# A change to a kernel

A Trainium2 kernel in raw Bass for eight cores. Each change is traced through the code before it is run; then its result is given, and at the end why.

## The inputs

From the reference program:

~~~python
kernel_name = 'mk_prb_d2_jaxref_r8_879a21'
~~~

The reference program's inputs, by name, type and shape, before any split over the cores:

~~~text
L0_attn_inputs: float32 [4, 512, 512]
L0_attn_conv_w: float32 [3, 512, 384]
L0_attn_conv_b: float32 [384]
L0_attn_wq: float32 [128, 16, 64]
L0_attn_bq: float32 [16, 64]
L0_attn_wk: float32 [128, 16, 64]
L0_attn_bk: float32 [16, 64]
L0_attn_wv: float32 [128, 16, 64]
L0_attn_bv: float32 [16, 64]
L0_attn_wo: float32 [16, 64, 128]
L0_attn_bo: float32 [128]
L0_attn_proj_w: float32 [128, 512]
L0_attn_proj_b: float32 [512]
L0_ffn_W_base: float32 [512, 512]
L0_ffn_b_base: float32 [512]
L0_ffn_W_router: float32 [8, 512]
L0_ffn_A_stack: float32 [8, 16, 512]
L0_ffn_B_stack: float32 [8, 512, 16]
L1_attn_wq: float32 [512, 512]
L1_attn_bq: float32 [512]
L1_attn_wk: float32 [512, 512]
L1_attn_bk: float32 [512]
L1_attn_wv: float32 [512, 512]
L1_attn_bv: float32 [512]
L1_attn_wl: float32 [512, 512]
L1_attn_bl: float32 [512]
L1_ffn_qweight_gu: uint32 [64, 2752]
L1_ffn_qzeros_gu: uint32 [4, 344]
L1_ffn_scales_gu: float32 [4, 2752]
L1_ffn_g_idx_gu: int32 [512]
L1_ffn_qweight_down: uint32 [172, 512]
L1_ffn_qzeros_down: uint32 [10, 64]
L1_ffn_scales_down: float32 [10, 512]
L1_ffn_g_idx_down: int32 [1376]
~~~

## The kernel

This version passes the check below. Parts that the changes do not touch are left out, as marked.

~~~python
import math
from contextlib import ExitStack
import concourse.bass as bass
from concourse import mybir
F32 = mybir.dt.float32
BF16 = mybir.dt.bfloat16
U32 = mybir.dt.uint32
U16 = mybir.dt.uint16
U8 = mybir.dt.uint8
I32 = mybir.dt.int32
ALU = mybir.AluOpType
ACT = mybir.ActivationFunctionType
AX_X = mybir.AxisListType.X
P = 128
CORES = 8
BATCH, SEQ, D = 4, 512, 512
L = BATCH * SEQ // CORES
HALVES = SEQ // L
NT = L // P
KD = D // P
EPS = 1e-5
TAPS = 3
LC = L + TAPS - 1
NTC = -(-LC // P)
W = 128
H0, DH0 = 16, 64
HG = 4
NHG = H0 // HG
NBLK = L // P
STEPS = NHG * NBLK
NPAIR = H0 * DH0 // P
# ... lines 32 to 39 left out
R_WK = R_WQ + H0 * DH0
R_WV = R_WK + H0 * DH0
R_AR = R_WV + H0 * DH0
R_BASE = R_AR + KD * AR
R_WO = R_BASE + KD * D
R_PROJ = R_WO + NPAIR * W
# ... lines 46 to 59 left out
NG = P // TPG
NCH = NT
# ... lines 62 to 65 left out
FT = -(-INTER // P)
NPACK = 8
G_GU, G_D = D // P, INTER // P
GU_COLS = 2 * FT * P
GU_ROW = GU_COLS + GU_COLS // NPACK
D_ROW = D + D // NPACK
N_INDEX = KD + FT
C_SHIFT, C_LOW, C_ONES, N_CONTROL = N_INDEX, N_INDEX + 1, N_INDEX + 2, N_INDEX + 3
B_CONV, B_Q, B_K, B_V, B_O, B_Q1, B_K1 = 0, 3, 11, 19, 27, 28, 32
N_BF = 36
def spread(ap, n):
    return ap.unsqueeze(2).broadcast_to([ap.shape[0], ap.shape[1], n])
# ... lines 78 to 105 left out
            offset += self.bytes_of(shape, dt)
        return made
def layer0(nc, ctx, at, ps, x, w_conv_in, w_rest_in, bias_f, proj_b, base_b, ident, ident_bf, causal, iota8,
           w1_in, gu_packed_in, d_packed_in, gu_table, d_table, index_in, keep):
    x1, idf, w_conv, xin, w1, gu, idx, w1_loaded, w, dpk, sh, bf = (keep[n] for n in "x1 idf w_conv xin w1 gu idx w1_loaded w_rest dpk sh bf".split())
    def sem(name):
        return ctx.enter_context(nc.semaphore(name))
# ... lines 113 to 119 stand in the diff
    idb = sb("idb", [P, P], BF16)
    io8 = sb("io8", [P, NT * NE])
    gf = sb("gf", [P, N_INDEX])
    gn = sb("gn", [P, N_INDEX])
    mx = sb("mx", [P, 3, HG])
    nmx = sb("nmx", [P, 3, HG])
    sums = sb("sums", [P, 3, HG])
    rsum = sb("rsum", [P, 3, HG])
    stats = sb("stats", [P, NTC, 6])
    mv = sb("mv", [P, NTC, 2])
    veps = sb("veps", [P, NTC])
    rstd = sb("rstd", [P, NTC])
    mhalf = sb("mhalf", [P, NTC])
    rmx = sb("rmx", [P, NT])
    rp = sb("rp", [P, NT, NE])
    rs = sb("rs", [P, NT])
    top = sb("top", [P, NT, 8])
    topi = sb("topi", [P, NT, 8], U32)
    topf = sb("topf", [P, NT, 8])
    wsel = sb("wsel", [P, NT, 2])
    eq = sb("eq", [P, 2, NT, NE])
    comb = sb("comb", [P, NT, NE])
    MM, SC, PT, AV, BASE = 0, 2, 4, 5, 6
    CONV = (MM, MM + 1, BASE)
    XT = SC
    carry = carrier_of(nc, ctx, "carrier")
    const_in, brow_in, ident_in, index_loaded = (sem(n) for n in "const_in brow_in ident_in index_loaded".split())
# ... lines 147 to 155 stand in the diff
    st_done, ve_ready, rstd_ready, xn_ready = sem("st_done"), sem("ve_ready"), sem("rstd_ready"), sem("xn_ready")
# ... lines 157 to 163 stand in the diff
    av_done, o_ready, wo_done = sem("av_done"), sem("o_ready"), sem("wo_done")
    hT_full, hT_ready, a_ready = sem("hT_full"), sem("hT_ready"), sem("a_ready")
    res_ready, base_full, x1_ready, st1_done = sem("res_ready"), keep["base_full"], sem("x1_ready"), keep["st1_done"]
    N_CONST = 4
    S_ROUTER = (1, 2, 3, 4, 5, 6)
# ... lines 169 to 177 stand in the diff
    AHEAD = 2
    gi, shift_gu, low, ones = sh[:, 0:N_INDEX], *(sh[:, n:n + 1].bitcast(U32) for n in (C_SHIFT, C_LOW, C_ONES))
    def gu_turned(dve, k):
        z = gu[:, k, GU_COLS:GU_ROW].bitcast(U32)
        dve.wait_ge(gu_in[k], 16)
        dve.tensor_scalar(z, z, ones, None, ALU.bitwise_xor).then_inc(gu_z_turned, 1)
    def gu_split(dve, k):
        zv = gu[:, k, GU_COLS:GU_ROW].bitcast(U32).rearrange("p (b n) -> p b n", b=2 * FT)
        halves = zt[:, k % 2, :].rearrange("p (b h n) -> p b h n", b=2 * FT, h=2)
        dve.wait_ge(gu_z_turned, k + 1)
        if k >= 2:
            dve.wait_ge(gu_sum, k - 1)
        dve.tensor_scalar(halves[:, :, 0, :], zv, low, None, ALU.bitwise_and).then_inc(gu_z_split, 1)
        dve.tensor_scalar(halves[:, :, 1, :], zv, 4, low, ALU.logical_shift_right, ALU.bitwise_and).then_inc(gu_z_split, 1)
    def gu_summed(dve, k):
        dve.wait_ge(gu_nib, k + 1)
        dve.wait_ge(gu_z_split, 2 * k + 2)
        v = pk[:, k, :].bitcast(U16)
        dve.tensor_tensor(v, v, zt[:, k % 2, :].bitcast(U16), ALU.add).then_inc(gu_sum, 1)
    def gu_scaled(dve, k, half):
        c = slice(half * GU_COLS // 2, (half + 1) * GU_COLS // 2)
        dve.wait_ge(gu_sum, k + 1)
        v = gu[:, k, c]
        dve.scalar_tensor_tensor(v, pk[:, k, :].bitcast(U8)[:, c], 16.0, v, ALU.subtract, ALU.mult).then_inc(gu_made, 1)
    keep["gu_steps"] = (gu_turned, gu_split, gu_summed, gu_scaled)
    def mm_bank(use, hg=0):
        n = {"q": 3 * hg + (hg > 0), "k": 3 * hg + 1 + (hg > 0), "v": 3 * hg + 2 + (hg > 0), "ar": 3, "hT": 3 * NHG + 1, "wo": 3 * NHG + 2}[use]
        return MM + n % 2
# ... lines 206 to 219 stand in the diff
        sp.dma_start(io8[:], iota8).then_inc(const_in, 16)
        def rest(n):
            c = slice(*REST_LOADS[n])
            sp.dma_start(w[:, c], w_rest_in[:, c]).then_inc(rest_in[n], 16)
        for n in range(3):
            rest(n)
        rest(3)
# ... lines 227 to 233 stand in the diff
            sp.dma_start(w1[:, c], w1_in[:, c]).then_inc(w1_loaded[n], 16)
        sp.dma_start(x1[:], x[1:1 + L, :].rearrange("(t p) d -> p t d", p=P)).then_inc(res_in, 16)
        sp.dma_start(brow[:], bass.AP(proj_b.tensor, 0, [[0, P], [1, D]])).then_inc(brow_in, 16)
        sp.dma_start(brow2[:], bass.AP(base_b.tensor, 0, [[0, P], [1, D]])).then_inc(brow_in, 16)
        sp.dma_start(dpk[:].rearrange("p n c -> p (n c)"), d_packed_in).then_inc(keep["dpk_in"], 16)
    def on_pool(pool):
        def gather(k):
            pool.indirect_dma_start(gu[:, k, :], None, gu_table, bass.IndirectOffsetOnAxis(idx[:, k:k + 1], 0)).then_inc(gu_in[k], 16)
# ... lines 242 to 254 stand in the diff
            pv = prob[:, s % 3, :].rearrange("p (h k) -> p h k", h=HG)
            pool.tensor_tensor(pv, pv, spread(rsum[:, s % 3, :], P), ALU.mult).then_inc(prob_ready, 1)
            if s == S_RESIDUAL:
                pool.wait_ge(brow_in, 32)
                pool.tensor_tensor(brow[:], brow[:], brow2[:], ALU.add).then_inc(brow_ready, 1)
                pool.wait_ge(brow_ready, 1)
                pool.wait_ge(res_in, 16)
            if S_RESIDUAL <= s < S_RESIDUAL + NT:
                t = s - S_RESIDUAL
                pool.tensor_tensor(x1[:, t, :], x1[:, t, :], brow[:], ALU.add).then_inc(res_ready, 1)
        pool.wait_ge(v_full, NHG)
# ... lines 266 to 268 left out
        for n in range(D_FIRST, D_SECOND):
            pool.indirect_dma_start(keep["d"][:, n, :], None, d_table, bass.IndirectOffsetOnAxis(idx[:, KD + n:KD + n + 1], 0)).then_inc(keep["d_in"][n], 16)
    def on_act(act):
        def bias(col, r=slice(0, P)):
            return bf[r, col:col + 1]
        def queries(hg):
            act.wait_ge(q_full, hg + 1)
# ... lines 276 to 287 stand in the diff
                act.wait_ge(tr_full, s - 2)
            for h in range(HG):
                e = act.activation(prob[:, s % 3, h * P:(h + 1) * P], ps[:, SC + s % 2, h * P:(h + 1) * P], ACT.Exp,
                                   bias=nmx[:, s % 3, h:h + 1], scale=DH0 ** -0.5, accum_out=sums[:, s % 3, h:h + 1])
            e.then_inc(exp_done, 1)
        def outputs(hg):
            act.wait_ge(av_done, NBLK * (hg + 1))
            for hp in range(2):
                act.activation(o[:, 2 * hg + hp, :], ps[:, AV, hp * L:(hp + 1) * L], ACT.Identity,
                               bias=bias(B_V + 2 * hg + hp)).then_inc(o_ready, 1)
        for k in range(0, KD, 2):
            act.wait_ge(xt_done, k + 1)
            act.activation(xT[:, k, :], ps[:, XT + k, 0:LC], ACT.Copy).then_inc(xT_act, 1)
        act.wait_ge(const_in, 16 * N_CONST)
# ... lines 302 to 320 stand in the diff
                act.wait_ge(router_chain, 2)
                act.activation(rp[:], rp[:], ACT.Exp).then_inc(router_exp, 1)
            if s == STEPS:
                act.wait_ge(hT_full, 1)
                act.activation(hT[:], ps[:, mm_bank("hT"), 0:L], ACT.Copy).then_inc(hT_ready, 1)
        act.wait_ge(wo_done, 1)
        act.activation(a[:], ps[:, mm_bank("wo"), 0:L], ACT.Identity, bias=bias(B_O)).then_inc(a_ready, 1)
    def on_dve(dve):
        def norm():
# ... lines 330 to 332 left out
            dve.wait_ge(zeroed, 1)
# ... lines 334 to 338 left out
            dve.tensor_scalar(veps[:], mv[:, :, 1], EPS, None, ALU.add).then_inc(ve_ready, 1)
            dve.wait_ge(rstd_ready, 1)
            for t in range(NTC):
                v = xin[0:tile_rows(t), t, :]
                dve.tensor_scalar(v, v, mv[0:tile_rows(t), t, 0:1], rstd[0:tile_rows(t), t:t + 1], ALU.subtract, ALU.mult).then_inc(xn_ready, 1)
        def indices():
            def step(n, ins):
                ins.then_inc(index_chain, 1)
                dve.wait_ge(index_chain, n)
            dve.wait_ge(index_loaded, 16)
            step(1, dve.tensor_copy(gf[:], gi))
            parts = ((slice(0, KD), G_GU), (slice(KD, KD + FT), G_D))
            for c, g in parts:
                e = dve.tensor_scalar(gn[:, c], gf[:, c], 0.0, float(g), ALU.is_lt, ALU.mult)
            step(2, e)
            step(3, dve.tensor_tensor(gf[:], gf[:], gn[:], ALU.add))
            for c, g in parts:
# ... lines 356 to 371 stand in the diff
            dve.tensor_copy(vh[:, :, hg * n:(hg + 1) * n], ps[:, mm_bank("v", hg), :].rearrange("p (b n) -> p b n", b=NBLK)).then_inc(v_ready, 1)
        def chain(n, ins):
            ins.then_inc(router_chain, 1)
            dve.wait_ge(router_chain, n)
        def router_shift():
            dve.wait_ge(har_ready, 1)
            chain(1, dve.tensor_reduce(rmx[:], har[:, :, ER:AR], AX_X, ALU.max))
            chain(2, dve.tensor_tensor(rp[:], har[:, :, ER:AR], spread(rmx[:], NE), ALU.subtract))
        def router_probs():
            dve.wait_ge(router_exp, 1)
            chain(3, dve.tensor_reduce(rs[:], rp[:], AX_X, ALU.add))
            chain(4, dve.reciprocal(rs[:], rs[:]))
            chain(5, dve.tensor_tensor(rp[:], rp[:], spread(rs[:], NE), ALU.mult))
# ... lines 385 to 393 left out
        def router_share():
            dve.tensor_tensor(rs[:], top[:, :, 0], top[:, :, 1], ALU.add)
            chain(8, dve.tensor_copy(topf[:], topi[:]))
            chain(9, dve.reciprocal(rs[:], rs[:]))
            chain(10, dve.tensor_tensor(wsel[:], top[:, :, 0:2], spread(rs[:], 2), ALU.mult))
        def router_combine():
            iov = io8[:].rearrange("p (t e) -> p t e", t=NT)
            for j in range(2):
                e = dve.tensor_tensor(eq[:, j, :, :], iov, spread(topf[:, :, j], NE), ALU.is_equal)
            chain(11, e)
            for j in range(2):
                e = dve.tensor_tensor(eq[:, j, :, :], eq[:, j, :, :], spread(wsel[:, :, j], NE), ALU.mult)
            chain(12, e)
            chain(R_STEPS, dve.tensor_tensor(comb[:], eq[:, 0, :, :], eq[:, 1, :, :], ALU.add))
        def router_weigh():
            for t in range(NT):
                hv = har[:, t, 0:ER].rearrange("p (e r) -> p e r", e=NE)
                dve.scalar_tensor_tensor(hv, hv, LORA_SCALE, spread(comb[:, t, :], RANK), ALU.mult, ALU.mult).then_inc(comb_ready, 1)
        ROUTER = (router_shift, router_probs, router_top, router_share, router_combine, router_weigh)
        def maxes(s):
            dve.wait_ge(sc_full, s + 1)
            dve.tensor_reduce(mx[:, s % 3, :], ps[:, SC + s % 2, :].rearrange("p (h k) -> p h k", h=HG), AX_X, ALU.max).then_inc(mx_ready, 1)
            dve.wait_ge(mx_ready, s + 1)
            if s >= 3:
                dve.wait_ge(exp_done, s - 2)
            dve.tensor_scalar(nmx[:, s % 3, :], mx[:, s % 3, :], -DH0 ** -0.5, None, ALU.mult).then_inc(nmx_ready, 1)
        def recips(s):
            dve.wait_ge(exp_done, s + 1)
            if s >= 3:
                dve.wait_ge(prob_ready, s - 2)
            dve.reciprocal(rsum[:, s % 3, :], sums[:, s % 3, :]).then_inc(rsum_ready, 1)
        def probT_copy(s):
            dve.wait_ge(tr_full, s + 1)
# ... lines 427 to 447 stand in the diff
                probT_copy(s - 2)
            if s % NBLK == 1 and s // NBLK + AHEAD < NHG:
                values(s // NBLK + AHEAD)
# ... lines 451 to 457 stand in the diff
                gu_summed(dve, S_PREPARED[s])
            if s in S_SCALED:
                gu_scaled(dve, *S_SCALED[s])
        for t in range(NT):
            dve.wait_ge(base_full, t + 1)
            dve.wait_ge(res_ready, NT)
            dve.tensor_tensor(x1[:, t, :], ps[:, BASE + t, :], x1[:, t, :], ALU.add).then_inc(x1_ready, 1)
# ... lines 465 to 470 left out
            dve.tensor_scalar(keep["veps1"][:, t:t + 1], keep["mv1"][:, t, 1:2], EPS, None, ALU.add).then_inc(keep["ve1_ready"], 1)
    def on_pe(pe):
# ... lines 473 to 479 left out
        def convolution():
            for j in range(TAPS):
                for k in range(KD):
# ... lines 483 to 489 left out
                    for m in range(3):
                        last = pe.matmul(ps[:, CONV[m], 0:L], w_conv[:, c + m * W:c + (m + 1) * W], xT[:, k, j:j + L], start=first, stop=end)
                        if end:
                            last.then_inc(conv_full, 1)
        def project_q(hg):
            if hg == 0:
                pe.wait_ge(conv_ready, 1)
                pe.wait_ge(rest_in[0], 16)
# ... lines 498 to 505 stand in the diff
            last.then_inc(q_full, 1)
        def project_k(hg):
            if hg == 0:
                pe.wait_ge(conv_ready, 2)
                pe.wait_ge(rest_in[1], 16)
            elif hg == 1:
                pe.wait_ge(har_ready, 1)
            else:
                pe.wait_ge(v_ready, hg)
            for hp in range(2):
                c = R_WK + (2 * hg + hp) * P
                last = pe.matmul(ps[:, mm_bank("k", hg), hp * L:(hp + 1) * L], w[:, c:c + P], conv[:, 1, :], start=True, stop=True)
            last.then_inc(k_full, 1)
        def project_v(hg):
            pe.wait_ge(q_ready, 2 * hg + 2)
            if hg == 0:
                pe.wait_ge(conv_ready, 3)
                pe.wait_ge(rest_in[2], 16)
            n = HG * DH0
            for b in range(NBLK):
                last = pe.matmul(ps[:, mm_bank("v", hg), b * n:(b + 1) * n], conv[:, 2, b * P:(b + 1) * P],
                                 w[:, R_WV + hg * n:R_WV + (hg + 1) * n], start=True, stop=True)
            last.then_inc(v_full, 1)
# ... lines 529 to 536 stand in the diff
                    last = pe.matmul(ps[:, mm_bank("ar"), t * AR:(t + 1) * AR], xT[:, k, tokens(t)], w[:, R_AR + k * AR:R_AR + (k + 1) * AR],
                                     start=(k == 0), stop=(k == KD - 1))
            last.then_inc(ar_full, 1)
        def base(t):
            pe.wait_ge(rest_in[4], 16)
            for k in range(KD):
                last = pe.matmul(ps[:, BASE + t, :], xT[:, k, tokens(t)], w[:, R_BASE + k * D:R_BASE + (k + 1) * D], start=(k == 0), stop=False, skip_group_check=True)
            if t == NT - 1:
                last.then_inc(base_read, 1)
        def scores(s):
# ... lines 547 to 561 stand in the diff
            if s >= 1:
                pe.wait_ge(probT_ready, s)
            for h in range(HG):
                last = pe.transpose(ps[:, PT, h * P:(h + 1) * P], prob[:, s % 3, h * P:(h + 1) * P], idf[:])
            last.then_inc(tr_full, 1)
        def weighted(s):
            hg, b = s // NBLK, s % NBLK
            pe.wait_ge(probT_ready, s + 1)
            if b == 0:
                pe.wait_ge(v_ready, hg + 1)
                if hg > 0:
                    pe.wait_ge(o_ready, 2 * hg)
            for h in range(HG):
                r, c = DH0 * (h % 2), h // 2 * L + b * P
                last = pe.matmul(ps[r:r + DH0, AV, c:c + P], vh[:, b, (hg * HG + h) * DH0:(hg * HG + h + 1) * DH0],
                                 probT[:, s % 2, h * P:(h + 1) * P], start=True, stop=True, skip_group_check=True)
            last.then_inc(av_done, 1)
        def out_proj(hg):
            pe.wait_ge(o_ready, 2 * hg + 2)
            if hg == 0:
                pe.wait_ge(v_ready, NHG)
                pe.wait_ge(rest_in[5], 16)
            for hp in range(2):
                n = 2 * hg + hp
                last = pe.matmul(ps[:, mm_bank("wo"), 0:L], w[:, R_WO + n * W:R_WO + (n + 1) * W], o[:, n, :], start=(n == 0), stop=(n == NPAIR - 1), skip_group_check=True)
            if hg == NHG - 1:
# ... lines 588 to 595 stand in the diff
        pe.wait_ge(ident_in, 16)
        transposes_in()
        convolution()
        project_q(0)
        project_k(0)
        project_v(0)
        project_ar()
        project_q(1)
        project_k(1)
        project_v(1)
        pe.wait_ge(const_in, 16 * N_CONST)
        for s in range(STEPS + 3):
            if s < STEPS:
                scores(s)
            if s % NBLK == 0 and s // NBLK + AHEAD < NHG:
                project_q(s // NBLK + AHEAD)
                project_k(s // NBLK + AHEAD)
            if s % NBLK == 1 and s // NBLK + AHEAD < NHG:
                project_v(s // NBLK + AHEAD)
            if s in S_BASE:
                base(S_BASE.index(s))
            if s == STEPS:
                adapters_turned()
                out_proj(0)
                out_proj(1)
            if s == STEPS + 1:
                out_proj(2)
            if 2 <= s < STEPS + 2:
                transposes(s - 2)
            if 3 <= s:
                weighted(s - 3)
        pe.wait_ge(hT_ready, 1)
        pe.wait_ge(rest_in[6], 16)
        for t in range(NT):
            pe.matmul(ps[:, BASE + t, :], hT[:, t * P:(t + 1) * P], w[:, R_B:R_B + D], start=False, stop=False, skip_group_check=True)
        out_proj(NHG - 1)
        pe.wait_ge(a_ready, 1)
        for t in range(NT):
            pe.matmul(ps[:, BASE + t, :], a[:, t * P:(t + 1) * P], w[:, R_PROJ:R_PROJ + D], start=False, stop=True, skip_group_check=True).then_inc(base_full, 1)
    return on_sync, on_pool, on_act, on_dve, on_pe
def layer1(nc, ctx, at, ps, bias_f, bv1, d_table, qk_dram, out, keep):
    x1, idf, w1, gu, d, idx, mv, w1_loaded, dpk, sh, bf = (keep[n] for n in "x1 idf w1 gu d idx mv1 w1_loaded dpk sh bf".split())
    def sem(name):
        return ctx.enter_context(nc.semaphore(name))
    sb = at.small
# ... lines 641 to 644 left out
    th, gs, h = at.row(at.w1 + 2 * third, (("th", [P, 2, L], F32), ("gs", [P, 2, L], F32), ("h", [P, NH, L], F32)))
    vb, xT, xn, qb, kb, vp3, qk3 = at.row(at.stage, (
        ("vb", [P, NCH, NG, 2, TPG, 2, DH1], BF16), ("xT1", [P, KD, L], F32), ("xn1", [P, NT, D], F32),
        ("qb", [KS, H1, L], BF16), ("kb", [KS, H1, L], BF16), ("vp3", [P, NCH, NG, 3, DH1], BF16), ("qk3", [P, NQK, 3, L], BF16)))
# ... lines 649 to 652 left out
    rf = at("rf", [P, 2, L], F32, at.rest + 4 * FT * D_ROW)
    bvb = at("bvb", [P, D], F32, at.stage + STAGE - 4 * D)
    mx, sm, rs = at.row(at.stage + 32768 + 4096, (("mx1", [P, NCH, NG], F32), ("sm1", [P, NCH, NG], F32), ("rs1", [P, NCH, NG], F32)))
    veps = keep["veps1"]
    rstd = sb("rstd1", [P, NT])
    mhalf = sb("mhalf1", [P, NT])
    MM, ACC, SC, OUT = 0, 2, 4, 6
    TR, XT = SC, SC
    carry = carrier_of(nc, ctx, "carrier1")
    const_in, qk_in, out_out = sem("const1_in"), sem("qk_in"), sem("out_out")
    qk_out = [sem("q_out"), sem("k_out")]
# ... lines 664 to 669 left out
    s_ = {n: sem(n) for n in names.split()}
# ... lines 671 to 675 left out
    shift, low, ones = (sh[:, n:n + 1].bitcast(U32) for n in (C_SHIFT, C_LOW, C_ONES))
# ... lines 677 to 679 left out
    def on_sync(sp):
        sp.dma_start(bvb[:], bass.AP(bv1.tensor, 0, [[0, P], [1, D]])).then_inc(const_in, 16)
        for u in range(NQK):
            sp.wait_ge(s_["lo_ready"], u + 1)
            sp.dma_start(qk_dram[u // NQ, u % NQ].rearrange("w p t -> p w t"), qk3[:, u, :, :]).then_inc(qk_out[u // NQ], 16)
            if u % NQ == NQ - 1:
                n, dst, parts = ((0, qb, QPARTS), (1, kb, KPARTS))[u // NQ]
                sp.wait_ge(qk_out[n], 16 * NQ)
                for place, part in enumerate(parts):
                    src = bass.AP(qk_dram.tensor, (n * NQ * 3 + part) * P * L, [[HPT * L, DH1], [3 * P * L, NQ], [1, HPT * L]])
                    own = dst[place:KS:len(parts), :, :].rearrange("p (u h) t -> p u (h t)", h=HPT)
                    sp.dma_start(own, src).then_inc(qk_in, 16)
        for t in range(NT):
            sp.wait_ge(s_["y_done"], t + 1)
            sp.dma_start(out[t * P:(t + 1) * P, :], x1[:, t, :]).then_inc(out_out, 16)
        sp.wait_ge(out_out, 16 * NT)
    def on_pool(pool):
# ... lines 697 to 707 left out
        def normalise(c):
            pool.wait_ge(s_["rs_ready"], c + 1)
            pool.tensor_tensor(S[:, c, :, :], S[:, c, :, :], spread(rs[:, c, :], H1), ALU.mult).then_inc(s_["p_ready"], 1)
# ... lines 711 to 713 left out
        def context(c):
            pool.wait_ge(s_["ct_ready"], c + 1)
            v = x1[:, c, :].rearrange("p (h d) -> p h d", d=DH1)
            pool.tensor_tensor(v, v, ct[:, 0, :, :].rearrange("p d h -> p h d"), ALU.add).then_inc(s_["x1c_ready"], 1)
# ... lines 718 to 725 left out
        for u in range(NQK):
            last_qk(u)
            g = slice(u % NQ * (NG // NQ), (u % NQ + 1) * (NG // NQ))
# ... lines 729 to 732 left out
        after = {3: (normalise, 0), 4: (normalise, 1), 5: (last_part, 0), 6: (last_part, 1), 9: (context, 0), 10: (context, 1)}
        for f, c in ((normalise, 0), (normalise, 1), (last_part, 0), (last_part, 1), (context, 0), (context, 1)):
            f(c)
    def on_act(act):
        def qk_parts(u):
            act.wait_ge(s_["qk_full"], u + 1)
            act.activation(qk3[:, u, 0, :], ps[:, MM + u % 2, 0:L], ACT.Identity, bias=bf[:, B_Q1 + u:B_Q1 + u + 1]).then_inc(s_["hi_ready"], 1)
# ... lines 740 to 747 left out
        def place_l(c):
            act.wait_ge(s_["vl_ready"], c + 1)
            act.wait_ge(s_["zeroed1"], NQK)
            for q in range(TPG):
                r = slice(32 * q, 32 * q + 32)
                last = act.activation(vb[r, c, :, 1, q, 0, :], vp3[r, c, :, 2, :], ACT.Copy)
            last.then_inc(s_["v_l_placed"], 1)
        def exps(c):
            act.wait_ge(s_["sub_ready"], 2 * c + 2)
            v = S[:, c, :, :].rearrange("p g t -> p (g t)")
            act.activation(v, v, ACT.Exp, scale=DH1 ** -0.5).then_inc(s_["exp_ready"], 1)
# ... lines 759 to 772 left out
        def gate_tanh(m):
# ... lines 774 to 776 left out
            act.activation(th[:, m % 2, :], ps[:, MM + m % 2, 0:L], ACT.Tanh, scale=0.5).then_inc(s_["th_done"], 1)
        for k in range(0, KD, 2):
            act.wait_ge(s_["xt_done1"], k + 1)
            act.activation(by_place(xT[:, k, :]), by_token(ps[:, XT + k, 0:L]), ACT.Copy).then_inc(s_["xT_act1"], 1)
# ... lines 781 to 788 left out
        at = {3: ((exps, 0),), 4: ((exps, 1),), 5: ((prob_hi, 0), (prob_mid, 0)), 6: ((prob_hi, 1), (prob_mid, 1)), 7: ((o_copy, 0),), 8: ((o_copy, 1),)}
# ... lines 790 to 794 left out
    def on_dve(dve):
        def norm():
            for t in range(NT):
                dve.wait_ge(s_["rstd_ready1"], t + 1)
                dve.tensor_scalar(xn[:, t, :].rearrange("p (b r) -> p b r", b=NPACK), x1[:, t, :].rearrange("p (r b) -> p b r", b=NPACK),
                                  mv[:, t, 0:1], rstd[:, t:t + 1], ALU.subtract, ALU.mult).then_inc(s_["xn_ready1"], 1)
        def rest(u):
# ... lines 802 to 804 left out
            dve.scalar_tensor_tensor(rf[:, u % 2, :], ps[:, MM + u % 2, 0:L], bf[:, B_Q1 + u:B_Q1 + u + 1], qk3[:, u, 0, :], ALU.add, ALU.subtract).then_inc(s_["r_ready"], 1)
        def value_rows(c):
            dve.wait_ge(const_in, 16)
            dve.wait_ge(s_["v_full1"], c + 1)
            dve.tensor_tensor(yf[:, c, :], ps[:, MM + c % 2, :], bvb[:], ALU.add).then_inc(s_["y_ready"], 1)
            dve.wait_ge(s_["y_ready"], c + 1)
            dve.transpose(vT[:, c, :], yf[:, c, :]).then_inc(s_["vT_ready"], 1)
        def place_hm(c):
            dve.wait_ge(s_["vm_ready"], c + 1)
            dve.wait_ge(s_["zeroed1"], NQK)
            for q in range(TPG):
                r = slice(32 * q, 32 * q + 32)
                last = dve.tensor_copy(vb[r, c, :, 0, q, :, :], vp3[r, c, :, 0:2, :])
            last.then_inc(s_["v_hm_placed"], 1)
        def max_sub(c):
            dve.wait_ge(s_["sc_full1"], c + 1)
            for hf in range(2):
                g = slice(hf * HB, (hf + 1) * HB)
                v = ps[:, SC + hf, :].rearrange("p (g t) -> p g t", t=H1)
                dve.tensor_reduce(mx[:, c, g], v, AX_X, ALU.max).then_inc(s_["mx_ready1"], 1)
            for hf in range(2):
                g = slice(hf * HB, (hf + 1) * HB)
                v = ps[:, SC + hf, :].rearrange("p (g t) -> p g t", t=H1)
                dve.wait_ge(s_["mx_ready1"], 2 * c + 2)
                dve.tensor_tensor(S[:, c, g, :], v, spread(mx[:, c, g], H1), ALU.subtract).then_inc(s_["sub_ready"], 1)
        def sums(c):
            dve.wait_ge(s_["exp_ready"], c + 1)
            dve.tensor_reduce(sm[:, c, :], S[:, c, :, :], AX_X, ALU.add).then_inc(s_["sum_ready"], 1)
# ... lines 833 to 840 left out
        def fold(c):
# ... lines 842 to 844 left out
            for hf in range(2):
                v = ps[:, TR + hf, :].rearrange("p (n w d) -> p n d w", w=2, d=DH1)
                dve.tensor_reduce(cx[:, hf * HB:(hf + 1) * HB, :], v, AX_X, ALU.add).then_inc(s_["cx_ready"], 1)
# ... lines 848 to 851 left out
        def d_nibbles():
            dve.wait_ge(keep["dpk_in"], 16)
            v = dpk[:].rearrange("p n c -> p (n c)")
            dve.tensor_scalar(v, v, shift, low, ALU.logical_shift_right, ALU.bitwise_and).then_inc(s_["d_nib"], 1)
        def d_prepared():
            for n in range(FT):
                dve.wait_ge(d_in[n], 16)
            z, half = d[:, :, D:D_ROW].bitcast(U32), D // NPACK
# ... lines 860 to 862 left out
            dve.tensor_scalar(dzt[:, :, 0:half], z, low, None, ALU.bitwise_and).then_inc(s_["d_z_split"], 1)
            dve.tensor_scalar(dzt[:, :, half:2 * half], z, 4, low, ALU.logical_shift_right, ALU.bitwise_and).then_inc(s_["d_z_split"], 1)
# ... lines 865 to 867 left out
            dve.tensor_tensor(v, v, dzt[:].rearrange("p n c -> p (n c)").bitcast(U16), ALU.add).then_inc(s_["d_sum"], 1)
        def d_scaled(n):
            dve.wait_ge(s_["d_sum"], 1)
            v = d[:, n, 0:D]
            dve.scalar_tensor_tensor(v, dpk[:, n, :].bitcast(U8), 16.0, v, ALU.subtract, ALU.mult).then_inc(s_["d_made"], 1)
        def gated(m):
            b = m % 2
            dve.wait_ge(s_["th_done"], m + 1)
            dve.scalar_tensor_tensor(gs[:, b, :], th[:, b, :], 1.0, ps[:, MM + b, 0:L], ALU.add, ALU.mult).then_inc(s_["gs_done"], 1)
# ... lines 877 to 879 left out
            dve.tensor_tensor(by_token(h[:, m % NH, :]), by_place(gs[:, b, :]), by_place(ps[:, MM + b, L:2 * L]), ALU.mult).then_inc(s_["h_ready"], 1)
        norm()
        for k in range(1, KD, 2):
            dve.wait_ge(s_["xt_done1"], k + 1)
            dve.tensor_copy(by_place(xT[:, k, :]), by_token(ps[:, XT + k, 0:L])).then_inc(s_["xT_dve1"], 1)
# ... lines 885 to 899 left out
        before = {3: ((max_sub, 0),), 4: ((sums, 0), (max_sub, 1)), 5: ((turn, 0), (sums, 1), (prob_rest, 0)), 6: ((turn, 1), (prob_rest, 1))}
        after = {8: ((fold, 0),), 9: ((fold, 1),)}
# ... lines 902 to 910 left out
        for t in range(NT):
# ... lines 912 to 914 left out
            dve.scalar_tensor_tensor(v, ps[:, ACC + t, :].rearrange("p (b i) -> p b i", b=2), 0.5, v, ALU.mult, ALU.add).then_inc(s_["y_done"], 1)
    def on_pe(pe):
# ... lines 917 to 922 left out
        def project_qk(u):
# ... lines 924 to 927 left out
            for k in range(KD):
# ... lines 929 to 932 left out
                last = pe.matmul(ps[:, MM + u % 2, 0:L], w1[:, c:c + P], xT[:, k, :], start=(k == 0), stop=(k == KD - 1))
            last.then_inc(s_["qk_full"], 1)
        def project_v(c):
            pe.wait_ge(w1_loaded[2], 16)
            pe.wait_ge(s_["r_ready"], NQK - 1 + c)
            for k in range(KD):
                n = (2 * KD + k) * D
                last = pe.matmul(ps[:, MM + c % 2, :], xT[:, k, c * P:(c + 1) * P], w1[:, n:n + D], start=(k == 0), stop=(k == KD - 1))
            last.then_inc(s_["v_full1"], 1)
        def scores(c):
            pe.wait_ge(qk_in, 16 * (len(QPARTS) + len(KPARTS)))
            if c > 0:
                pe.wait_ge(s_["sub_ready"], 2 * c)
            for g in range(NG):
                for q in range(TPG):
                    t = c * P + NG * q + g
                    col = (g % HB) * H1
                    last = pe.matmul(ps[32 * q:32 * q + 32, SC + g // HB, col:col + H1], qb[:, :, t], kb[:, :, t],
                                     start=True, stop=True, skip_group_check=True)
            last.then_inc(s_["sc_full1"], 1)
        def weighted(c):
            pe.wait_ge(s_["pl_ready"], c + 1)
            pe.wait_ge(s_["v_hm_placed"], c + 1)
            pe.wait_ge(s_["v_l_placed"], c + 1)
            if c > 0:
                pe.wait_ge(s_["o_ready1"], 2 * c)
            for g in range(NG):
                out_g = ps[:, OUT + g // HB, (g % HB) * H1:(g % HB + 1) * H1]
                p3 = [pp[:, c, n, g * H1:(g + 1) * H1] for n in range(3)]
                v_hm, v_l0 = (vb[:, c, g, n, :, :, :].rearrange("p q w d -> p (q w d)") for n in range(2))
                for n in range(3):
                    pe.matmul(out_g, v_hm, p3[n], start=(n == 0), stop=False, skip_group_check=True)
                last = pe.matmul(out_g, v_l0, p3[0], start=False, stop=True, skip_group_check=True)
            last.then_inc(s_["av_done1"], 1)
# ... lines 967 to 1011 left out
def block_kernel(nc, x, w_conv_in, w_rest_in, bias_f, proj_b, base_b, w1_in, bv1, gu_packed_in, gu_table, d_packed_in, d_table, index_in,
                 ident, ident_bf, causal, iota8, out):
    qk_dram = nc.dram_tensor("qk_dram", [2, NQ, 3, P, L], BF16, kind="Internal").ap()
    with ExitStack() as ctx:
        at = Sbuf(nc)
# ... lines 1017 to 1019 left out
        at.w1 = at.room(4 * N_W1)
        keep["w_conv"], keep["xin"] = at.row(at.w1, (("w_conv", [P, N_CONV], F32), ("xin", [P, NTC, D], F32)))
        keep["w1"] = at("w1", [P, N_W1], F32, at.w1)
        at.rest = at.room(max(4 * N_REST, 4 * FT * (D_ROW + D // 4)))
        keep["w_rest"], keep["d"] = at("w_rest", [P, N_REST], F32, at.rest), at("d", [P, FT, D_ROW], F32, at.rest)
        at.stage = at.room(STAGE)
        keep["d_in"] = [ctx.enter_context(nc.semaphore(f"d_in{n}")) for n in range(FT)]
        keep["w1_loaded"] = [ctx.enter_context(nc.semaphore(f"w1_loaded{n}")) for n in range(3)]
        for n in ("gu_made", "dpk_in", "base_full", "st1_done", "ve1_ready"):
            keep[n] = ctx.enter_context(nc.semaphore(n))
        ps = ctx.enter_context(nc.psum_tensor("ps", [P, 8, 512], F32))
# ... lines 1031 to 1070 left out
def kernel(**inputs):
# ... lines 1072 to 1093 left out
    index = np.concatenate([a["L1_ffn_g_idx_gu"][by_nibble], padded(a["L1_ffn_g_idx_down"], 0)[rows]]).reshape(-1, P).T
    index = np.concatenate([index, control], 1).astype(np.int32)
# ... lines 1096 to 1120 left out
~~~

## The check

Each version is built for the chip and then run in the instruction-level simulator with its race detector on. The run must end, and the outputs must be finite and agree with the reference within bounds. A version can fail by a data race, a semaphore race, a deadlock, NaN or inf, wrong values, a read of memory that it has not written, or a refusal by the build. The simulator fills memory that was never written with NaN and refuses most reads of bytes that still belong to an earlier tile.

## Change 1, to the kernel above

~~~diff
--- before.py
+++ after.py
@@ -113,7 +113,7 @@
     sb = at.small
     pk, zt = at.row(at.stage + KEYS_AT, (("pk", [P, KD, GU_COLS // 4], U32), ("zt", [P, 2, GU_COLS // 4], U32)))
     xT, conv, kh, prob, probT, qh, vh, a, har, hT, brow = at.row(at.stage, (
-        ("xT", [P, KD, LC], F32), ("conv", [P, 3, L], F32), ("kh", [P, NPAIR, 2, L], F32), ("prob", [P, 3, HG * P], F32),
+        ("xT", [P, KD, LC], F32), ("conv", [P, 3, L], F32), ("kh", [P, NPAIR, L], F32), ("prob", [P, 3, HG * P], F32),
         ("probT", [P, 2, HG * P], F32), ("qh", [P, NPAIR, L], F32), ("vh", [P, NBLK, H0 * DH0], F32), ("a", [P, L], F32),
         ("har", [P, NT, AR], F32), ("hT", [P, L], F32), ("brow", [P, D], F32)))
     o, brow2, neg = at.row(at.stage + KEYS_AT + 6 * GU_COLS, (("o", [P, NPAIR, L], F32), ("brow2", [P, D], F32), ("neg", [P, HG * P], BF16)))
@@ -147,9 +147,9 @@
     conv_in = [sem(f"conv_in{n}") for n in range(N_CONV_LOADS)]
     rest_in = [sem(f"rest_in{n}") for n in range(len(REST_LOADS))]
     x_in = [sem(f"x_in{t}") for t in range(NTC)]
-    res_in, packed_in = sem("res_in"), sem("packed_in")
+    res_in, packed_in = sem("res_in"), [sem(f"packed_in{k}") for k in range(KD)]
     gu_in = [sem(f"gu_in{k}") for k in range(KD)]
-    zeroed, kh_zeroed, mhalf_set, brow_ready = sem("zeroed"), sem("kh_zeroed"), sem("mhalf_set"), sem("brow_ready")
+    zeroed, mhalf_set, brow_ready = sem("zeroed"), sem("mhalf_set"), sem("brow_ready")
     index_chain, index_ready, gu_nib, gu_z_turned, gu_z_split, gu_sum = (
         sem(n) for n in "index_chain index_ready gu_nib gu_z_turned gu_z_split gu_sum".split())
     gu_made, base_read = keep["gu_made"], sem("base_read")
@@ -157,7 +157,7 @@
     xt_done, xT_act, xT_dve = sem("xt_done"), sem("xT_act"), sem("xT_dve")
     conv_full, conv_ready = sem("conv_full"), sem("conv_ready")
     q_full, k_full, v_full, ar_full = sem("q_full"), sem("k_full"), sem("v_full"), sem("ar_full")
-    q_ready, k_even_ready, k_odd_ready, v_ready, har_ready = sem("q_ready"), sem("k_even_ready"), sem("k_odd_ready"), sem("v_ready"), sem("har_ready")
+    q_ready, k_ready, v_ready, har_ready = sem("q_ready"), sem("k_ready"), sem("v_ready"), sem("har_ready")
     router_exp, router_chain, comb_ready = sem("router_exp"), sem("router_chain"), sem("comb_ready")
     sc_full, mx_ready, nmx_ready, exp_done = sem("sc_full"), sem("mx_ready"), sem("nmx_ready"), sem("exp_done")
     rsum_ready, prob_ready, tr_full, probT_ready = sem("rsum_ready"), sem("prob_ready"), sem("tr_full"), sem("probT_ready")
@@ -169,9 +169,10 @@
     R_STEPS = 13
     S_BASE = (5, 7)
     I_STEPS = 4
-    S_NIBBLES = 1
-    S_PREPARED = {2: 0, 4: 1, 6: 2}
-    S_SCALED = {2: (0, 0), 3: (0, 1), 4: (1, 0), 5: (1, 1), 6: (2, 0), 7: (2, 1)}
+    EARLY, S_NIBBLES = 2, 2
+    S_PREPARED = {3: 2}
+    S_SCALED = {4: (2, 0), 5: (2, 1)}
+    GATHER_AFTER = {2: 3, 3: 4}
     S_RESIDUAL = 4
     D_FIRST = 4 * R_AR // (4 * D_ROW)
     D_SECOND = 4 * R_WO // (4 * D_ROW)
@@ -206,14 +207,18 @@
     def tile_rows(t):
         return min(P, LC - t * P)
     def on_sync(sp):
+        def packed(k):
+            sp.dma_start(pk[:, k, :], gu_packed_in[:, k * GU_COLS // 4:(k + 1) * GU_COLS // 4]).then_inc(packed_in[k], 16)
+        sp.dma_start(sh[:], index_in).then_inc(index_loaded, 16)
         for t in range(NTC):
             sp.dma_start(xin[0:tile_rows(t), t, :], x[t * P:t * P + tile_rows(t), :]).then_inc(x_in[t], 16)
         sp.dma_start(idf[:], ident).then_inc(ident_in, 16)
         sp.dma_start(w_conv[:, 0:CONV_LOAD], w_conv_in[:, 0:CONV_LOAD]).then_inc(conv_in[0], 16)
-        sp.dma_start(sh[:], index_in).then_inc(index_loaded, 16)
         for n in range(1, N_CONV_LOADS):
             c = slice(n * CONV_LOAD, (n + 1) * CONV_LOAD)
             sp.dma_start(w_conv[:, c], w_conv_in[:, c]).then_inc(conv_in[n], 16)
+            if n <= EARLY:
+                packed(n - 1)
         sp.dma_start(bf[:], bias_f).then_inc(const_in, 16)
         sp.dma_start(idb[:], ident_bf).then_inc(const_in, 16)
         sp.dma_start(neg[:], causal).then_inc(const_in, 16)
@@ -227,7 +232,8 @@
         rest(4)
         rest(5)
         rest(6)
-        sp.dma_start(pk[:].rearrange("p k c -> p (k c)"), gu_packed_in).then_inc(packed_in, 16)
+        for k in range(EARLY, KD):
+            packed(k)
         sp.wait_ge(conv_full, 3)
         for n in range(3):
             c = slice(n * KD * D, (n + 1) * KD * D)
@@ -242,13 +248,12 @@
         pool.memset(mv[:], 0.0).then_inc(zeroed, 1)
         pool.memset(mhalf[:], -0.5).then_inc(mhalf_set, 1)
         pool.wait_ge(mhalf_set, 1)
-        for half in range(2):
-            pool.memset(kh[half * DH0:(half + 1) * DH0, :, 1 - half, :], 0.0).then_inc(kh_zeroed, 1)
-            pool.wait_ge(kh_zeroed, half + 1)
         pool.wait_ge(ve_ready, 1)
         pool.tensor_tensor(rstd[:], veps[:], mhalf[:], ALU.pow).then_inc(rstd_ready, 1)
         pool.wait_ge(index_ready, 1)
         for k in range(KD):
+            if k in GATHER_AFTER:
+                pool.wait_ge(rest_in[GATHER_AFTER[k]], 16)
             gather(k)
         for s in range(STEPS):
             pool.wait_ge(rsum_ready, s + 1)
@@ -276,12 +281,6 @@
             for hp in range(2):
                 act.activation(qh[:, 2 * hg + hp, :], ps[:, mm_bank("q", hg), hp * L:(hp + 1) * L], ACT.Identity,
                                bias=bias(B_Q + 2 * hg + hp)).then_inc(q_ready, 1)
-        def even_keys(hg):
-            act.wait_ge(k_full, hg + 1)
-            r = slice(0, DH0)
-            for hp in range(2):
-                act.activation(kh[r, 2 * hg + hp, 0, :], ps[r, mm_bank("k", hg), hp * L:(hp + 1) * L], ACT.Identity,
-                               bias=bias(B_K + 2 * hg + hp, r)).then_inc(k_even_ready, 1)
         def exps(s):
             act.wait_ge(nmx_ready, s + 1)
             if s >= 3:
@@ -302,19 +301,15 @@
         for m in range(3):
             act.wait_ge(conv_full, m + 1)
             act.activation(conv[:, m, :], ps[:, CONV[m], 0:L], ACT.Identity, bias=bias(B_CONV + m)).then_inc(conv_ready, 1)
-        act.wait_ge(kh_zeroed, 2)
         queries(0)
-        even_keys(0)
         act.wait_ge(ar_full, 1)
         act.activation(har[:], ps[:, mm_bank("ar"), 0:NT * AR].rearrange("p (t n) -> p t n", t=NT), ACT.Copy).then_inc(har_ready, 1)
         queries(1)
-        even_keys(1)
         for s in range(STEPS + 3):
             if s < STEPS:
                 exps(s)
             if s % NBLK == 0 and s // NBLK + AHEAD < NHG:
                 queries(s // NBLK + AHEAD)
-                even_keys(s // NBLK + AHEAD)
             if s % NBLK == 0 and s >= 4:
                 outputs((s - 4) // NBLK)
             if s == S_ROUTER[0] + 1:
@@ -356,16 +351,13 @@
                 e = dve.tensor_scalar(gf[:, c], gf[:, c], 0.0, float(g - 1), ALU.max, ALU.min)
             step(I_STEPS, e)
             dve.tensor_copy(idx[:], gf[:]).then_inc(index_ready, 1)
-        def gu_nibbles():
-            dve.wait_ge(packed_in, 16)
-            for k in range(KD):
-                dve.tensor_scalar(pk[:, k, :], pk[:, k, :], shift_gu, low, ALU.logical_shift_right, ALU.bitwise_and).then_inc(gu_nib, 1)
-        def odd_keys(hg):
+        def gu_nibbles(k):
+            dve.wait_ge(packed_in[k], 16)
+            dve.tensor_scalar(pk[:, k, :], pk[:, k, :], shift_gu, low, ALU.logical_shift_right, ALU.bitwise_and).then_inc(gu_nib, 1)
+        def keys(hg):
             dve.wait_ge(k_full, hg + 1)
-            r = slice(DH0, P)
-            for hp in range(2):
-                dve.tensor_scalar(kh[r, 2 * hg + hp, 1, :], ps[r, mm_bank("k", hg), hp * L:(hp + 1) * L],
-                                  bf[r, B_K + 2 * hg + hp:B_K + 2 * hg + hp + 1], None, ALU.add).then_inc(k_odd_ready, 1)
+            dve.tensor_tensor(kh[:, 2 * hg:2 * hg + 2, :], ps[:, mm_bank("k", hg), :].rearrange("p (n t) -> p n t", n=2),
+                              spread(bf[:, B_K + 2 * hg:B_K + 2 * hg + 2], L), ALU.add).then_inc(k_ready, 1)
         def values(hg):
             dve.wait_ge(v_full, hg + 1)
             n = HG * DH0
@@ -427,21 +419,27 @@
             if s >= 2:
                 dve.wait_ge(av_done, s - 1)
             dve.tensor_copy(probT[:, s % 2, :], ps[:, PT, :]).then_inc(probT_ready, 1)
+        indices()
         norm()
         for k in range(1, KD, 2):
             dve.wait_ge(xt_done, k + 1)
             dve.tensor_copy(xT[:, k, :], ps[:, XT + k, 0:LC]).then_inc(xT_dve, 1)
-        indices()
+        for k in range(EARLY):
+            gu_nibbles(k)
+            gu_turned(dve, k)
+            gu_split(dve, k)
+            gu_summed(dve, k)
+            for half in range(2):
+                gu_scaled(dve, k, half)
         dve.wait_ge(const_in, 16 * N_CONST)
-        dve.wait_ge(kh_zeroed, 2)
         for hg in range(AHEAD):
-            odd_keys(hg)
+            keys(hg)
             values(hg)
         for s in range(STEPS + 3):
             if s < STEPS:
                 maxes(s)
             if s % NBLK == 0 and s // NBLK + AHEAD < NHG:
-                odd_keys(s // NBLK + AHEAD)
+                keys(s // NBLK + AHEAD)
             if 1 <= s <= STEPS:
                 recips(s - 1)
             if 2 <= s < STEPS + 2:
@@ -451,7 +449,8 @@
             if s in S_ROUTER:
                 ROUTER[S_ROUTER.index(s)]()
             if s == S_NIBBLES:
-                gu_nibbles()
+                for k in range(EARLY, KD):
+                    gu_nibbles(k)
             if s in S_PREPARED:
                 gu_turned(dve, S_PREPARED[s])
                 gu_split(dve, S_PREPARED[s])
@@ -498,8 +497,7 @@
             elif hg == 1:
                 pe.wait_ge(v_ready, 1)
             else:
-                pe.wait_ge(k_even_ready, 2 * hg)
-                pe.wait_ge(k_odd_ready, 2 * hg)
+                pe.wait_ge(k_ready, hg)
             for hp in range(2):
                 c = R_WQ + (2 * hg + hp) * P
                 last = pe.matmul(ps[:, mm_bank("q", hg), hp * L:(hp + 1) * L], w[:, c:c + P], conv[:, 0, :], start=True, stop=True)
@@ -529,8 +527,7 @@
         def tokens(t):
             return slice(1 + t * P, 1 + (t + 1) * P)
         def project_ar():
-            pe.wait_ge(k_even_ready, 2)
-            pe.wait_ge(k_odd_ready, 2)
+            pe.wait_ge(k_ready, 1)
             pe.wait_ge(rest_in[3], 16)
             for t in range(NT):
                 for k in range(KD):
@@ -547,15 +544,14 @@
             hg, b = s // NBLK, s % NBLK
             if b == 0:
                 pe.wait_ge(q_ready, 2 * hg + 2)
-                pe.wait_ge(k_even_ready, 2 * hg + 2)
-                pe.wait_ge(k_odd_ready, 2 * hg + 2)
+                pe.wait_ge(k_ready, hg + 1)
             if s >= 2:
                 pe.wait_ge(exp_done, s - 1)
             bank = ps[:, SC + s % 2, :]
             pe.matmul(bank, idb[:], neg[:], start=True, stop=False, skip_group_check=True)
-            for hp in range(2):
-                last = pe.matmul(bank[:, hp * 2 * P:(hp + 1) * 2 * P], qh[:, 2 * hg + hp, b * P:(b + 1) * P],
-                                 kh[:, 2 * hg + hp, :, b * P:(b + 1) * P], start=False, stop=(hp == 1), skip_group_check=True)
+            for h in range(HG):
+                r, n = slice(DH0 * (h % 2), DH0 * (h % 2) + DH0), 2 * hg + h // 2
+                last = pe.matmul(bank[:, h * P:(h + 1) * P], qh[r, n, b * P:(b + 1) * P], kh[r, n, b * P:(b + 1) * P], start=False, stop=(h == HG - 1), skip_group_check=True)
             last.then_inc(sc_full, 1)
         def transposes(s):
             pe.wait_ge(prob_ready, s + 1)
@@ -588,8 +584,7 @@
                 last.then_inc(wo_done, 1)
         def adapters_turned():
             pe.wait_ge(comb_ready, NT)
-            pe.wait_ge(k_even_ready, 2 * NHG)
-            pe.wait_ge(k_odd_ready, 2 * NHG)
+            pe.wait_ge(k_ready, NHG)
             for t in range(NT):
                 last = pe.transpose(ps[:, mm_bank("hT"), t * P:(t + 1) * P], har[:, t, 0:ER], idf[:])
             last.then_inc(hT_full, 1)
~~~

### Trace

1. Hunks in order.
- `kh` shrinks from `[P, NPAIR, 2, L]` to `[P, NPAIR, L]`; later tiles of that row move down 8192 bytes.
- `packed_in` becomes KD semaphores; `kh_zeroed` goes; `k_even_ready` and `k_odd_ready` become `k_ready`.
- `EARLY`, `S_NIBBLES`, `S_PREPARED`, `S_SCALED` change; `GATHER_AFTER` is new.
- Sync: `sh` loads first, `packed(0)` and `packed(1)` among the convolution loads, the rest after `rest(6)`.
- Pool: the `kh` memsets go; gathers 2 and 3 wait on `rest_in`.
- ACT: `even_keys` goes.
- DVE: `gu_nibbles(k)`, `keys(hg)`, `indices()` before `norm()`, slots 0 and 1 prepared early.
- PE: key waits renamed; `scores` makes four K=64 matmuls in place of two K=128 ones.

2. Layout. New byte offsets: `xT` 0 to 4128, `conv` to 7200, `kh` to 15392, `prob` to 21536, `probT` to 25632, `qh` to 33824, `vh` to 42016. Every tile ends no higher than before, so nothing in this row reaches farther toward `pk` at `KEYS_AT`. Does a lower tile now meet a layer 1 write too soon? `xT1` and `xn1` are fed by the normalisation of `x1`, after `base_full`, whose last matmul follows every PE read of `qh`, `vh` and `a`. The wait inside the left-out Pool lines of layer 1 is not visible. No fault is shown.

3. Packed loads. `packed(k)` fills `pk[:, k, :]` from `k * GU_COLS // 4` to `(k + 1) * GU_COLS // 4`, and increments only `packed_in[k]`. In the loop n=1 loads k=0 and n=2 loads k=1; `range(EARLY, KD)` loads 2 and 3. This requires `N_CONV_LOADS` of at least 3, whose definition is left out. `gu_nibbles(k)` waits `packed_in[k]` at 16, the full count of one DMA, so partial completion cannot satisfy it.

4. Early DVE work: can it lock? `indices()` waits `index_loaded`, now the first DMA, and raises `index_ready` before `norm()`. Pool sets `zeroed`, then waits `ve_ready`, which `norm()` gives after `zeroed`; Pool answers with `rstd_ready` and gathers. DVE copies `xT` before waiting for `gu_in[0]`, so PE can finish its convolution meanwhile. Gathers 2 and 3 wait `rest_in[3]` and `rest_in[4]`; the SP lines issuing them precede `sp.wait_ge(conv_full, 3)`. No cycle appears. `sh` is loaded before `low`, `ones` and `shift_gu` are read, because `indices()` already waited.

5. Counters of the slots. For k=0: `gu_nib` 1, `gu_z_turned` 1, `gu_z_split` 2, `gu_sum` 1, `gu_made` 2. For k=1: 2, 2, 4, 2, 4. At s=2 nibbles 2 and 3 take `gu_nib` to 4. At s=3, k=2: `gu_split` waits `gu_sum` >= 1 before reusing `zt` slot 0, satisfied; `gu_summed` wants `gu_z_split` >= 6, which arrives. At s=4 and 5 the two halves scale after `gu_sum` 3. Slot 3 was not in the old tables either; it goes through `keep["gu_steps"]`. The in-place chain `pk` nibble, sum, scale has a wait at each stage. Counts agree.

6. `keys(hg)`: output `kh[:, 2 * hg:2 * hg + 2, :]` is [128,2,256]; PSUM input is one 512-column bank; the other input is `bf[:, B_K + 2 * hg:...]` spread to [128,2,256]. Only one tensor input is in PSUM, as the hardware requires. `const_in` has been waited. One increment per group, four in all.

7. Banks under the new waits. q0 0, k0 1, v0 0, ar 1, q1 0, k1 1, v1 0, q2 1, k2 0, v2 1, q3 0, k3 1, v3 0, hT 1. `project_ar` overwrites k0 behind `k_ready` 1; q2 overwrites k1 behind `k_ready` 2; q3 overwrites k2 behind 3; hT overwrites k3 behind 4. `scores` for group hg waits `k_ready` hg+1 and `q_ready` 2*hg+2. All are closed. `kh_zeroed` has no remaining waiter, and no zero half of `kh` is read now.

8. `scores`, first trip s=0: bank `SC + 0` = 2. The mask matmul `pe.matmul(bank, idb[:], neg[:], start=True` sets all 512 columns. Then h=0 takes rows 0 to 63 of `qh`/`kh` pair 0 into columns 0 to 127; h=1 takes rows 64 to 127 into 128 to 255; h=2 rows 0 to 63 of pair 1; h=3 rows 64 to 127. Values: each head contracts over its own 64 rows, the same as the old zero padding gave. The written bits are set by the mask, and the heads add in disjoint columns, so the sums are right if the writes are ordered.

9. Are they ordered? Operands starting at partition 0 and at 64 put h=0 and h=1 in different row tiles of the array. Both outputs cover partitions 0 to 127 of bank 2, all four quadrants. The Trainium skill's PSUM page states that different row tiles may not access one bank at the same time, that software must synchronise them, and that two such writes of one tiling mode to one bank × quadrant raise a collision from four columns up. Each matmul here writes 128 columns.

10. Does PE order close it? The TensorE page says matmuls start and complete in program order, but it also shows row-tiled ones overlapping, starts about 4 ns apart. Start order therefore does not keep h=1 from writing while h=0 writes. The loop has no wait between the four; only the last increments `sc_full`. At s=1 the same occurs in bank 3, and at s=7 in bank 3 with pairs 6 and 7. The old matmuls took all 128 partitions, hence one row tile, and never met this.

11. Other tiled outputs. `weighted(s)` changes the output partition `r` but contracts all 128 rows: column tiles with disjoint partitions, which are allowed to share a bank. Only `scores` has the hazard.

12. Weighing. Semaphores, layout and values close on the printed lines. What stands is the pair h=0 and h=1, unordered writers of bank 2 from row tiles 0 and 64, met at the first `scores(0)`. It is structural on each of the eight steps. The doubt is whether the race detector models row tiles; if it does not, the arithmetic would agree. The expected failure is a PSUM bank conflict.

Verdict before the run: it fails with a data race (chance of passing: 36 in 100).

### Result

The version failed with a data race.

~~~text
PsumBankConflict: PSUM bank conflict (core 0): PE WRITE(ps) and the earlier PE WRITE(ps) both use PSUM bank 2, partitions 0-31, and nothing orders them: the earlier instruction is PE instruction #70 and engine PE is only synchronized with PE instructions through #64. PSUM collision: two Tensor Engine matmuls from different row tiles (stationary operands at SBUF partitions 0 and 64, tiling mode 64x128) write the same PSUM bank quadrant (partitions 0-127 and 0-127) without ordering. The PE array runs different row tiles of one tiling mode concurrently; on trn2 this is NRT error 1004 (PSUM_COLLISION) at 4 or more fp32 columns per matmul and silently wrong sums at 1-2 columns.
Prior Instruction I-1073 :  PE Matmult out=[dt.float32@ps_set+1024:[[4096, 128], [1, 128]]] in=[dt.float32@kh_68_set:[[2048, 64], [1, 128]], dt.float32@qh_71_set:[[2048, 64], [1, 128]]] start_tensor_calc=False stop_tensor_calc=False tile_size=(64, 128) tile_position=(0, 0) 
Current Instruction I-1074 :  PE Matmult out=[dt.float32@ps_set+1152:[[4096, 128], [1, 128]]] in=[dt.float32@kh_68_set+131072:[[2048, 64], [1, 128]], dt.float32@qh_71_set+131072:[[2048, 64], [1, 128]]] start_tensor_calc=False stop_tensor_calc=False tile_size=(64, 128) tile_position=(64, 0) 
~~~

## Trying a fix

Steps 9 and 10 found it: #70 is `h=0` of `scores(0)` at tile position (0, 0), I-1074 is `h=1` at (64, 0), both in bank 2, PE synchronized only through #64. Grouping even heads before odd ones leaves one crossing; a completion wait orders it.

~~~diff
--- before.py
+++ after.py
@@ -161,4 +161,5 @@
     router_exp, router_chain, comb_ready = sem("router_exp"), sem("router_chain"), sem("comb_ready")
     sc_full, mx_ready, nmx_ready, exp_done = sem("sc_full"), sem("mx_ready"), sem("nmx_ready"), sem("exp_done")
+    sc_even = sem("sc_even")
     rsum_ready, prob_ready, tr_full, probT_ready = sem("rsum_ready"), sem("prob_ready"), sem("tr_full"), sem("probT_ready")
     av_done, o_ready, wo_done = sem("av_done"), sem("o_ready"), sem("wo_done")
@@ -550,5 +551,8 @@
             bank = ps[:, SC + s % 2, :]
             pe.matmul(bank, idb[:], neg[:], start=True, stop=False, skip_group_check=True)
-            for h in range(HG):
+            for h in (*range(0, HG, 2), *range(1, HG, 2)):
+                if h == 1:
+                    last.then_inc(sc_even, 1)
+                    pe.wait_ge(sc_even, s + 1)
                 r, n = slice(DH0 * (h % 2), DH0 * (h % 2) + DH0), 2 * hg + h // 2
                 last = pe.matmul(bank[:, h * P:(h + 1) * P], qh[r, n, b * P:(b + 1) * P], kh[r, n, b * P:(b + 1) * P], start=False, stop=(h == HG - 1), skip_group_check=True)
~~~

Heads 0 and 2 share row tile 0; head 2 raises `sc_even` to s + 1 before heads 1 and 3 start on row tile 64. Head 3 remains last, so `stop` and `sc_full` keep their places, and the wait cannot lock. One semaphore is added, and the total is not printed. The remaining risk is a fault hidden behind the first, likely in the early slot work or the lowered tiles, whose surroundings are partly left out. Chance of passing: 85 in 100.

The patched version passed the check.

The run confirms that one ordered crossing per score step suffices and that no second fault appears; the patched version was not run on a chip. The patch cures the fault: both even heads complete before an odd head writes their bank, and every odd head needs that order. It gives up the overlap of the two row tiles inside `scores`. The four K=64 matmuls remain, and no other printed place needs mending.

## Why change 1 failed

The deciding rule, in the message and on the Trainium skill's PSUM page, is that different row tiles of one tiling mode may not access one bank × quadrant at the same time, and that software must order them; disjoint columns do not help. The passing kernel multiplied all 128 partitions against zero-padded keys, hence one row tile, for which queue order is enough. A chip would be harmed: that page measured error 1004 at four or more columns per matmul (this kernel not run there).

The trace in hindsight. The forecast before the run was right; steps 9 and 10 decided it.

Recounted: the layout ends (7200, 15392, 21536, 25632, 33824, 42016), step 5's counters and step 7's bank parities hold. A slip is in step 1's list, which says `EARLY` changes: the diff adds it, as it adds `GATHER_AFTER`.

The result settles step 12's doubt: the detector does model row tiles. Step 2 rested on left-out Pool lines, step 3 on the left-out `N_CONV_LOADS`. The patched version leaves the lines of steps 2 to 7 as the change made them and passes, so the run bears out that the early slot work does not lock and that the lowered tiles meet no early write.

To carry over. When a matmul's contraction is cut to a partition slice, take the row tile from where its operands start, and check that matmuls from different row tiles of one tiling mode share no PSUM bank × quadrant or are ordered by a completion wait or an explicit drain; disjoint columns do not separate them.
